# A change to a kernel

A Trainium2 kernel in raw Bass. Each change is traced through the code before it is run; then its result is given, and at the end why.

## The inputs

From the reference program:

~~~python
kernel_name = 'mk_lm_tower_d2_tok_ids256_r4_8c5da0'
~~~

The reference program's inputs, by name, type and shape:

~~~text
x: int32 [32, 512]
L0_tok_turns: float32 [50257, 4]
L0_tok_poly_coeffs: float32 [4, 5, 64]
L0_attn_Q: float32 [8, 64, 64]
L0_attn_E: float32 [8, 64, 64]
L0_ffn_gamma: float32 [64]
L0_ffn_beta: float32 [64]
L0_ffn_Wr: float32 [64, 8]
L0_ffn_br: float32 [8]
L0_ffn_W1: float32 [8, 64, 128]
L0_ffn_b1: float32 [8, 128]
L0_ffn_W2: float32 [8, 128, 64]
L0_ffn_b2: float32 [8, 64]
L1_attn_wq: float32 [1024, 64]
L1_attn_wkv: float32 [128, 64]
L1_attn_wo: float32 [64, 1024]
L1_attn_q_norm_w: float32 [64]
L1_attn_k_norm_w: float32 [64]
L1_ffn_attention_mask: float32 [8, 1, 1, 1024]
L1_ffn_wr: float32 [64, 1]
L1_ffn_br: float32 [1]
L1_ffn_w1: float32 [64, 256]
L1_ffn_b1: float32 [256]
L1_ffn_w2: float32 [256, 64]
L1_ffn_b2: float32 [64]
~~~

## The kernel

This version passes the check below. Parts that the changes do not touch are left out, as marked.

~~~python
from contextlib import ExitStack
import numpy as np
import concourse.bass as bass
# ... lines 4 to 9 stand in the diff
ACT = mybir.ActivationFunctionType
AX = mybir.AxisListType.X
P = 128
B, S, D = 32, 512, 64
NT = S // P
TURNS, DEG = 4, 5
# ... lines 16 to 18 left out
NE, HID = 8, 128
NQ = 16
NP = NQ // 2
FF = 256
FC = FF // P
KEEP = 255
EPS = 1e-5
RMS_EPS = 1.1920929e-07
NEG = -1e30
TAKEN = -3.0e38
QK = NQ + 1
VC = D + 1
BANK = 512
def wait(eng, sem, value):
    if isinstance(value, int) and value <= 0:
        return
    eng.wait_ge(sem, value)
def apart(eng, passed):
    eng.sem_inc(passed, 1)
def each(ap, n):
    return ap.unsqueeze(2).broadcast_to([ap.shape[0], ap.shape[1], n])
def flat(ap):
    return ap.rearrange("p a b -> p (a b)")
# ... lines 42 to 44 left out
def layernorm_dve(eng, b, src, cent, sq, st, dst, step, var_ready, rstd_ready, ready):
    base = LN_STEPS * b
    eng.tensor_reduce(st[:, 0, :], src, AX, ALU.add).then_inc(step, 1)
    eng.wait_ge(step, base + 1)
    eng.tensor_scalar(st[:, 1, :], st[:, 0, :], 1.0 / D, None, ALU.mult).then_inc(step, 1)
    eng.wait_ge(step, base + 2)
    eng.tensor_tensor(cent, src, each(st[:, 1, :], D), ALU.subtract).then_inc(step, 1)
    eng.wait_ge(step, base + 3)
    eng.tensor_tensor(sq, cent, cent, ALU.mult).then_inc(step, 1)
    eng.wait_ge(step, base + 4)
    eng.tensor_reduce(st[:, 2, :], sq, AX, ALU.add).then_inc(var_ready, 1)
    eng.wait_ge(rstd_ready, b + 1)
    for d in dst:
        last = eng.tensor_tensor(d, cent, each(st[:, 3, :], D), ALU.mult)
    last.then_inc(ready, 1)
def rstd_pool(eng, n, out, ssum, tmp, mhalf, width, eps, sum_ready, tmp_ready, ready, passed):
    eng.wait_ge(sum_ready, n + 1)
    apart(eng, passed)
    eng.tensor_scalar(tmp, ssum, 1.0 / width, eps, ALU.mult, ALU.add).then_inc(tmp_ready, 1)
    eng.wait_ge(tmp_ready, n + 1)
    eng.tensor_tensor(out, tmp, mhalf, ALU.pow).then_inc(ready, 1)
def batches(eng, body, first=0, last=B):
# ... lines 67 to 69 left out
def embed_attend_experts(nc, w, ids, turns, hid, psum):
    with ExitStack() as ctx:
        def sb(name, shape, dt=F32):
            return ctx.enter_context(nc.sbuf_tensor(name, shape, dt))
        def sem(name):
            return ctx.enter_context(nc.semaphore(name))
        def bank(n, lo, hi, parts=P):
# ... lines 77 to 161 left out
        passed_pool, passed_pe, passed_dve = (sem(f"s1_passed_{e}") for e in ("pool", "pe", "dve"))
# ... lines 163 to 188 left out
                pool.tensor_tensor(r, t, w["mhalf"][:, 0:NT], ALU.pow).then_inc(s_zvt, 1)
# ... lines 190 to 197 left out
                pool.tensor_tensor(t, t, w["mhalf"][:, 0:NT], ALU.pow).then_inc(s_zvt, 1)
# ... lines 199 to 211 left out
        def _(pe):
            def mm(out, lhsT, rhs, start=True, stop=True):
                return pe.matmul(out, lhsT, rhs, start=start, stop=stop)
# ... lines 215 to 226 left out
            def project(b):
                pe.wait_ge(s_r, b + 1)
                for j in range(NT):
                    last = pe.transpose(bank(0, j * P, j * P + P), r2[:, j, :, :].rearrange("p a b -> p (a b)"),
                                        w["ident"][:, :])
                last.then_inc(s_rT, 1)
                pe.wait_ge(s_rTs, b + 1)
                for p in range(HP0):
                    if p == 1:
                        wait(pe, s_Oms, NT * b)
                    if p >= 2:
                        pe.wait_ge(s_As, HP0 * b + p - 1)
                    mm(bank(1 + p % 2, 0, S), w["qw0"][:, p * P:(p + 1) * P], rT[0:D, :]).then_inc(s_A, 1)
            def attend(b, j):
# ... lines 241 to 270 left out
                dst = bank(0, 5 * D, 6 * D)
# ... lines 272 to 338 left out
        def _(act):
# ... lines 340 to 342 left out
            def project(b):
                act.wait_ge(s_rT, b + 1)
                act.copy(rT[:, :], bank(0, 0, S)).then_inc(s_rTs, 1)
                for p in range(HP0):
                    act.wait_ge(s_A, HP0 * b + p + 1)
                    act.copy(AT[:, p, :], bank(1 + p % 2, 0, S)).then_inc(s_As, 1)
# ... lines 349 to 357 left out
            def expert_input(b):
                act.wait_ge(s_zT, b + 1)
                wait(act, s_hT, NE * b)
                act.activation(xnT[:, :], bank(4, 0, S, D), ACT.Identity, bias=w["bet"][:, 0:1],
                               scale=w["gam"][:, 0:1]).then_inc(s_xn, 1)
# ... lines 363 to 399 left out
        def _(dve):
            def powers(b):
# ... lines 402 to 414 left out
                dve.tensor_scalar(tk[:, 4, :], gath[:, :], 0.0, 2.0, ALU.is_ge, ALU.mult).then_inc(s_tk, 1)
                dve.wait_ge(s_tk, base + 6)
                dve.scalar_tensor_tensor(xv[:, :, 1], tk[:, 4, :], -1.0, tk[:, 3, :], ALU.add, ALU.mult).then_inc(s_tk, 1)
                dve.wait_ge(s_tk, base + 7)
                dve.tensor_tensor(xv[:, :, 2], xv[:, :, 1], xv[:, :, 1], ALU.mult).then_inc(s_tk, 1)
                dve.wait_ge(s_tk, base + 8)
                dve.tensor_tensor(xv[:, :, 3], xv[:, :, 1], xv[:, :, 2], ALU.mult).then_inc(s_tk, 1)
                dve.tensor_tensor(xv[:, :, 4], xv[:, :, 2], xv[:, :, 2], ALU.mult).then_inc(s_xp, 1)
            def attend_input(b):
                dve.wait_ge(s_h0, b + 1)
                dve.tensor_copy(flat(h0[:, :, :]), bank(1, 0, NT * D)).then_inc(s_h0s, 1)
# ... lines 426 to 429 left out
            def attend(b, j):
# ... lines 431 to 433 left out
                dve.tensor_tensor(Om[:, j % 2, :, :], psum[:, 2 * BANK:4 * BANK].rearrange("p (h t) -> p h t", t=P),
                                  w["causal"][:, :].unsqueeze(1).broadcast_to([P, H0, P]), ALU.mult).then_inc(s_Oms, 1)
                if j >= 1:
# ... lines 437 to 439 left out
                    else:
                        dve.wait_ge(s_GE, 3 * b + j - 1)
                        dve.tensor_tensor(Gs[:, :], Gs[:, :], bank(0, 0, D, D), ALU.add).then_inc(s_Gs, 1)
            def residual(b, j):
                dve.wait_ge(s_att, NT * b + j + 1)
                dve.tensor_tensor(h1[:, j, :], h0[:, j, :], bank(0, 5 * D, 6 * D), ALU.add).then_inc(s_h1, 1)
# ... lines 446 to 450 left out
            def gate(b):
                base = GATE_STEPS * b
                dve.wait_ge(s_lg, b + 1)
                dve.tensor_tensor(lg[:, :, :], bank(4, 0, NT * NE).rearrange("p (a e) -> p a e", e=NE),
                                  w["br0"][:, :].unsqueeze(1).broadcast_to([P, NT, NE]), ALU.add).then_inc(s_gate, 1)
# ... lines 456 to 463 left out
                dve.tensor_tensor(gd[:, 0, :], top[:, :, 0], top[:, :, 1], ALU.subtract).then_inc(s_gd, 1)
# ... lines 465 to 472 left out
                dve.tensor_scalar(gd[:, 3, :], gd[:, 1, :], -0.5, 0.5, ALU.mult, ALU.add).then_inc(s_gate, 1)
                dve.wait_ge(s_gate, base + 3 + 2 * NT)
                for k in range(2):
                    dve.tensor_tensor(gw[:, 2 + k, :, :], gw[:, k, :, :], each(gd[:, 2 + k, :], NE),
                                      ALU.mult).then_inc(s_gate, 1)
                dve.wait_ge(s_gate, base + 5 + 2 * NT)
                wait(dve, s_wT, b)
                dve.tensor_tensor(wfull[:, :, :], gw[:, 2, :, :], gw[:, 3, :, :], ALU.add).then_inc(s_w, 1)
            def start_sum(b):
                dve.wait_ge(s_b2, b + 1)
                dve.tensor_tensor(flat(acc[:, :, :]), flat(h1[:, :, :]), bank(4, 2 * P, 2 * P + NT * D),
                                  ALU.add).then_inc(s_acc0, 1)
            def add_expert(b, e):
                dve.wait_ge(s_y, NE * b + e + 1)
                dve.tensor_tensor(ytmp[:, e % 2, :, :], bank(7, 0, NT * D).rearrange("p (a d) -> p a d", d=D),
                                  each(wfull[:, :, e], D), ALU.mult).then_inc(s_yt, 1)
                dve.wait_ge(s_yt, NE * b + e + 1)
                if e == 0:
                    dve.wait_ge(s_acc0, b + 1)
                else:
                    dve.wait_ge(s_acc, NE * b + e)
                dst = acc[:, :, :] if e < NE - 1 else row(hid, b)
                dve.tensor_tensor(dst, acc[:, :, :], ytmp[:, e % 2, :, :], ALU.add).then_inc(s_acc, 1)
# ... lines 496 to 501 left out
            def both(b):
# ... lines 503 to 507 left out
                for j in range(NT):
                    attend(b, j)
                    add_expert(b - 1, 2 * j)
                    residual(b, j)
# ... lines 512 to 517 left out
            start_sum(B - 1)
            for e in range(NE):
                add_expert(B - 1, e)
def windowed_attention(nc, w, hid, psum):
    with ExitStack() as ctx:
        def sb(name, shape, dt=F32):
# ... lines 524 to 555 stand in the diff
        s_sq = sem("s2_sq")
        s_ssum = sem("s2_ssum")
        s_sst = sem("s2_sst")
        s_rms = sem("s2_rms")
# ... lines 560 to 568 stand in the diff
        s_e = sem("s2_e")
        s_p = sem("s2_p")
        s_pv = sem("s2_pv")
        s_rcp = sem("s2_rcp")
        s_o = sem("s2_o")
        s_oT = sem("s2_oT")
# ... lines 575 to 699 stand in the diff
                pe.wait_ge(s_p, n + 1)
                wait(pe, s_o, n)
# ... lines 702 to 757 stand in the diff
                wait(act, s_ssum, n)
                wait(act, s_pv, NP * (n - 2))
                act.activation(sq[:, :, :], qk_ps, ACT.Square)
                act.copy(vv[:, j, 0:D], v_ps).then_inc(s_sq, 1)
# ... lines 762 to 778 stand in the diff
                    if c == 0:
# ... lines 780 to 880 stand in the diff
            return ctx.enter_context(nc.sbuf_tensor(name, shape, dt))
        def sem(name):
            return ctx.enter_context(nc.semaphore(name))
        def bank(n, lo, hi, parts=P):
            return psum[0:parts, n * BANK + lo:n * BANK + hi]
        lnc = sb("lnc3", [P, NT, D])
# ... lines 887 to 889 left out
        xT = sb("xT3", [D, S])
        gf = sb("gf", [P, FC, S])
        wcol = sb("wcol", [P, NT])
        yb = sb("yb", [P, NT, D])
        wrow = sb("wrow", [1, S])
# ... lines 895 to 898 left out
        s_x = sem("s3_x")
        s_base = sem("s3_base")
        s_xT = sem("s3_xT")
        s_xTs = sem("s3_xTs")
# ... lines 903 to 912 left out
        passed_pool, passed_pe, passed_dve = (sem(f"s3_passed_{e}") for e in ("pool", "pe", "dve"))
# ... lines 914 to 928 left out
        def _(pe):
            def transpose_x(b):
                pe.wait_ge(s_x, b + 1)
                wait(pe, s_xTs, b)
                apart(pe, passed_pe)
                for j in range(NT):
                    last = pe.transpose(bank(0, j * P, j * P + P, D), x3[:, j, :], w["ident"][:, :])
                last.then_inc(s_xT, 1)
            def feed(b):
                pe.wait_ge(s_xTs, b + 1)
# ... lines 939 to 942 left out
                pe.matmul(bank(7, 0, S, 1), w["wrf"][:, :], xT[:, :], start=True, stop=True).then_inc(s_w, 1)
                for c in range(FC):
                    wait(pe, s_g, FC * b)
                    pe.matmul(bank(1 + c, 0, S), w["w1f"][:, c * P:(c + 1) * P], xT[:, :], start=True,
                              stop=True).then_inc(s_h, 1)
            def out(b):
                pe.wait_ge(s_g, FC * b + FC)
# ... lines 950 to 966 left out
        def _(act):
            def copy_xT(b):
                act.wait_ge(s_xT, b + 1)
                wait(act, s_h, FC * b)
                act.copy(xT[:, :], bank(0, 0, S, D)).then_inc(s_xTs, 1)
            def feed(b):
                act.wait_ge(s_w, b + 1)
                wait(act, s_wall, 16 * b)
                act.activation(wrow[:, :], bank(7, 0, S, 1), ACT.Identity,
                               bias=w["brf"][0:1, 0:1]).then_inc(s_wrow, 1)
                for c in range(FC):
                    act.wait_ge(s_h, FC * b + c + 1)
                    wait(act, s_y, b)
                    act.activation(gf[:, c, :], bank(1 + c, 0, S), ACT.Gelu_apprx_tanh,
                                   bias=w["b1f"][:, c:c + 1]).then_inc(s_g, 1)
# ... lines 982 to 990 left out
        def _(dve):
            def norm(b):
                wait(dve, s_xT, b)
                layernorm_dve(dve, b, row(hid, b), lnc[:, :, :], lnq[:, :, :], lns, [x3[:, :, :]],
                              s_ln, s_var, s_rstd, s_x)
                dve.wait_ge(s_x, b + 1)
                dve.tensor_tensor(row(hid, b), row(hid, b), x3[:, :, :], ALU.add).then_inc(s_base, 1)
            def out(b):
                dve.wait_ge(s_w, b + 1)
                wait(dve, s_zw, b)
                dve.tensor_scalar(wcol[:, :], bank(6, 0, NT), w["brf"][:, 0:1], None, ALU.add).then_inc(s_wcol, 1)
                dve.wait_ge(s_y, b + 1)
                dve.tensor_tensor(yb[:, :, :], bank(5, 0, NT * D).rearrange("p (a d) -> p a d", d=D),
                                  w["b2f"][:, :].unsqueeze(1).broadcast_to([P, NT, D]), ALU.add).then_inc(s_yb, 1)
                dve.wait_ge(s_yb, b + 1)
                dve.tensor_tensor(row(zw, b), yb[:, :, :], each(wcol[:, :], D), ALU.mult).then_inc(s_zw, 1)
# ... lines 1007 to 1014 left out
def select_and_store(nc, w, hid, zw, wall, psum, out):
    OG = 4
    ROUNDS = (KEEP + 1) // 8
    with ExitStack() as ctx:
        def sb(name, shape, dt=F32):
            return ctx.enter_context(nc.sbuf_tensor(name, shape, dt))
        def sem(name):
            return ctx.enter_context(nc.semaphore(name))
# ... lines 1023 to 1029 left out
        add = sb("add", [P, 2, OG, NT, D])
# ... lines 1031 to 1040 left out
        passed_pool, passed_pe, passed_dve = (sem(f"s4_passed_{e}") for e in ("pool", "pe", "dve"))
        block = ctx.enter_context(nc.Block())
        @block.vector
        def _(dve):
# ... lines 1045 to 1065 left out
            dve.scalar_tensor_tensor(sel[:, :], work[:, :], TAKEN, drop[:, :], ALU.is_equal,
                                     ALU.subtract).then_inc(s_sel, 1)
            dve.wait_ge(s_selT, 1)
            dve.tensor_copy(selT[:, :, :].rearrange("p a b -> p (a b)"), psum[:, 0:NT * B]).then_inc(s_selTs, 1)
            dve.wait_ge(s_selTs, 1)
            for q in range(B // OG):
# ... lines 1072 to 1075 left out
                dve.tensor_tensor(add[:, q % 2, :, :, :], zw[:, rows, :, :], m, ALU.mult).then_inc(s_add, 1)
                dve.wait_ge(s_add, q + 1)
                dve.tensor_tensor(hid[:, rows, :, :], hid[:, rows, :, :], add[:, q % 2, :, :, :],
                                  ALU.add).then_inc(s_out, 1)
        @block.tensor
        def _(pe):
            pe.wait_ge(s_sel, 1)
            for j in range(NT):
                last = pe.transpose(psum[:, j * B:(j + 1) * B], sel[:, j * P:(j + 1) * P], w["ident"][0:B, 0:B])
# ... lines 1085 to 1088 left out
                sp.wait_ge(s_out, q + 1)
                sp.dma_start(out_v[:, q * OG:(q + 1) * OG, :, :].rearrange("p b j d -> p (b j) d"),
                             hid[:, q * OG:(q + 1) * OG, :, :].rearrange("p b j d -> p (b j) d")).then_inc(s_done, 16)
            sp.wait_ge(s_done, 16 * (B // OG))
SHAPES = {
    "ident": (P, [P]), "causal": (P, [P]), "wmask_f": (P, [2 * P]), "cos_t": (P, [NT, D]), "sin_t": (P, [NT, D // 2]),
# ... lines 1095 to 1102 stand in the diff
    with ExitStack() as ctx:
        def sb(name, shape, dt=F32):
            return ctx.enter_context(nc.sbuf_tensor(name, shape, dt))
        def sem(name):
            return ctx.enter_context(nc.semaphore(name))
        w = {}
        for name, (parts, free) in SHAPES.items():
            w[name] = sb("c_" + name, [parts] + free)
# ... lines 1111 to 1123 stand in the diff
                for name in SHAPES:
                    parts, free = SHAPES[name]
                    dst = w[name]
                    dst = dst[:, :] if len(free) == 1 else dst[:, :, :]
                    sp.dma_start(dst, a[name]).then_inc(s_load, 16)
            @block.vector
            def _(dve):
                dve.wait_ge(s_load, 16 * len(SHAPES))
# ... lines 1132 to 1138 stand in the diff
        select_and_store(nc, w, hid, zw, wall, psum, out)
def layouts(x):
    f = {k: np.asarray(v) for k, v in x.items()}
    t = np.arange(S, dtype=np.float32)[:, None]
    freq = np.float32(10000.0) ** (-2.0 * np.arange(D // 2, dtype=np.float32) / D)
    theta = (t * freq[None, :].astype(np.float32)).astype(np.float32)
    cos = np.cos(theta).astype(np.float32).reshape(NT, P, D // 2).transpose(1, 0, 2)
    sin = np.sin(theta).astype(np.float32).reshape(NT, P, D // 2).transpose(1, 0, 2)
    q, k = np.arange(P)[:, None], np.arange(2 * P)[None, :] - P
    b2p = np.zeros((NT, NE, NT, D), np.float32)
    for j in range(NT):
        b2p[j, :, j, :] = f["L0_ffn_b2"]
    arrays = {
        "ident": np.eye(P, dtype=np.float32),
        "causal": np.triu(np.ones((P, P), np.float32)),
        "wmask_f": np.where((k <= q) & (q - k <= P), 0.0, NEG).astype(np.float32),
        "cos_t": np.repeat(cos, 2, axis=2), "sin_t": sin, "nsin_t": -sin,
        "iota8": np.tile(np.arange(NE, dtype=np.float32), (P, 1)),
        "iota_row": np.tile(np.arange(S, dtype=np.float32), (B, 1)),
        "mhalf": np.full((P, QK), -0.5, np.float32),
        "coef": f["L0_tok_poly_coeffs"].reshape(NF, D),
        "qw0": f["L0_attn_Q"].transpose(1, 0, 2).reshape(D, H0 * D),
        "ew0": f["L0_attn_E"].transpose(2, 0, 1).reshape(D, H0 * D),
        "gam": f["L0_ffn_gamma"].reshape(D, 1), "bet": f["L0_ffn_beta"].reshape(D, 1),
# ... lines 1163 to 1172 stand in the diff
    }
    arrays = {k: np.ascontiguousarray(v) for k, v in arrays.items()}
    ids = np.ascontiguousarray(f["x"].reshape(B * NT, P).T)
    return arrays, ids, np.ascontiguousarray(f["L0_tok_turns"])
def kernel(**inputs):
    import concourse.bacc as bacc
# ... lines 1179 to 1188 left out
    out = nc.dram_tensor("out", (B, S, D), F32, kind="ExternalOutput").ap()
# ... lines 1190 to 1192 left out
~~~

## The check

Each version is built for the chip and then run in the instruction-level simulator with its race detector on. The run must end, and the outputs must be finite and agree with the reference within bounds. A version can fail by a data race, a semaphore race, a deadlock, NaN or inf, wrong values, a read of memory that it has not written, or a refusal by the build. The simulator fills memory that was never written with NaN and refuses most reads of bytes that still belong to an earlier tile.

## Change 1, to the kernel above

~~~diff
--- before.py
+++ after.py
@@ -4,6 +4,7 @@
 from concourse import mybir
 F32 = mybir.dt.float32
 BF16 = mybir.dt.bfloat16
+F16 = mybir.dt.float16
 I32 = mybir.dt.int32
 U32 = mybir.dt.uint32
 ALU = mybir.AluOpType
@@ -524,32 +525,35 @@
             return ctx.enter_context(nc.sbuf_tensor(name, shape, dt))
         def sem(name):
             return ctx.enter_context(nc.semaphore(name))
+        NPROB = 4
         lnc = sb("lnc2", [P, NT, D])
         lnq = sb("lnq2", [P, NT, D])
         lns = sb("lns2", [P, 5, NT])
         x2 = sb("x2", [P, NT, D])
-        xT = sb("xT", [D, S])
+        xs = sb("xs", [P, NT, 2, D], F16)
+        xsT = sb("xsT", [P, S], F16)
         sq = sb("sq", [P, QK, D])
         ss = sb("ss", [P, 3, QK])
         ra = sb("ra", [P, QK, D])
         rb = sb("rb", [P, QK, D])
         rc = sb("rc", [P, QK, D])
-        qn = sb("qn", [P, QK + 1, D])
-        qT = sb("qT", [P, 2, NP, P])
-        qTb = sb("qTb", [P, 2, NP, P], BF16)
-        kT = sb("kT", [P, S])
-        kTb = sb("kTb", [P, S], BF16)
+        qn = sb("qn", [P, QK, D])
+        qs = sb("qs", [P, NQ + 2, 2, D], F16)
+        qT = sb("qT", [P, 2, NQ * P], F16)
+        kT = sb("kT", [P, 2, S], F16)
         vv = sb("vv", [P, NT, VC])
         mb = sb("mb", [P, 2, NQ], BF16)
-        prob = sb("prob", [P, 2, 2, 2, P])
+        prob = sb("prob", [P, NPROB, 2, 2, P])
         rcp = sb("rcp", [P, 2, 2])
-        o = sb("o", [P, NQ, D])
+        o = sb("o", [P, 2, NQ, D])
         oT = sb("oT", [P, NP, P])
         s_ln = sem("s2_ln")
         s_var = sem("s2_var")
         s_vt = sem("s2_vt")
         s_rstd = sem("s2_rstd")
         s_x = sem("s2_x")
+        s_xh = sem("s2_xh")
+        s_xl = sem("s2_xl")
         s_xT = sem("s2_xT")
         s_xTs = sem("s2_xTs")
         s_qkv = sem("s2_qkv")
@@ -560,9 +564,10 @@
         s_rab = sem("s2_rab")
         s_rot = sem("s2_rot")
         s_qn = sem("s2_qn")
+        s_qh = sem("s2_qh")
+        s_qs = sem("s2_qs")
         s_qkT = sem("s2_qkT")
         s_qTs = sem("s2_qTs")
-        s_qTb = sem("s2_qTb")
         s_S1 = sem("s2_S1")
         s_m = sem("s2_m")
         s_ST = sem("s2_ST")
@@ -575,125 +580,128 @@
         s_oTs = sem("s2_oTs")
         s_y = sem("s2_y")
         s_h = sem("s2_h")
+        passed_pool, passed_pe = (sem(f"s2_passed_{e}") for e in ("pool", "pe"))
         proj = psum[:, 0:3 * BANK]
         qk_ps = proj[:, 0:QK * D].rearrange("p (h d) -> p h d", d=D)
         v_ps = proj[:, QK * D:(QK + 1) * D]
-        kT_ps = proj[:, 1152:1152 + P]
+        qT_ps = psum[:, 0:2 * BANK].bitcast(F16)
+        kT_ps = psum[:, 2 * BANK:2 * BANK + P].bitcast(F16)
         y_ps = proj[:, 1280:1280 + D]
         def blocks(j):
             return 2 if j > 0 else 1
-        def pair(bank):
-            return psum[:, bank * BANK:(bank + 2) * BANK].rearrange("p (h c) -> p h c", h=2)
-        def probs(j, i):
-            return prob[:, i % 2, :, :, :]
-        def tiles(eng, step, final):
-            def batch(b, last):
-                for j in range(NT):
-                    if j + 1 < NT:
-                        step(b, j, b, j + 1)
-                    elif not last:
-                        step(b, j, b + 1, 0)
-                    else:
-                        final(b, j)
-            batch(0, False)
+        def after(b, j, n):
+            if isinstance(b, int) and NT * b + j + n >= NT * B:
+                return None
+            return (b + (j + n) // NT, (j + n) % NT)
+        def tiles(eng, step):
+            for j in range(NT):
+                step(0, j)
             with eng.Fori(1, B - 1, 1) as b:
-                batch(b, False)
-            batch(B - 1, True)
-        passed_pool, passed_pe, passed_dve = (sem(f"s2_passed_{e}") for e in ("pool", "pe", "dve"))
+                for j in range(NT):
+                    step(b, j)
+            for j in range(NT):
+                step(B - 1, j)
         block = ctx.enter_context(nc.Block())
         @block.gpsimd
         def _(pool):
             def norm(b):
                 rstd_pool(pool, b, lns[:, 3, :], lns[:, 2, :], lns[:, 4, :], w["mhalf"][:, 0:NT], D, EPS,
                           s_var, s_vt, s_rstd, passed_pool)
-            def rotate(b, j):
+            def add_rotation(b, j):
                 n = NT * b + j
-                rstd_pool(pool, n, ss[:, 2, :], ss[:, 0, :], ss[:, 1, :], w["mhalf"][:, :], D, RMS_EPS,
+                pool.wait_ge(s_rab, n + 1)
+                wait(pool, s_qn, n)
+                pool.tensor_tensor(rc[:, :, :], ra[:, :, :], rb[:, :, :], ALU.add).then_inc(s_rot, 1)
+            def rms(b, j):
+                rstd_pool(pool, NT * b + j, ss[:, 2, :], ss[:, 0, :], ss[:, 1, :], w["mhalf"][:, :], D, RMS_EPS,
                           s_ssum, s_sst, s_rms, passed_pool)
-                pool.wait_ge(s_rab, n + 1)
-                pool.tensor_tensor(rc[:, :, :], ra[:, :, :], rb[:, :, :], ALU.add).then_inc(s_rot, 1)
-            def round_qk(b, j):
-                n = NT * b + j
-                pool.wait_ge(s_qTs, n + 1)
-                wait(pool, s_m, NP * (n - 1))
+            def window(b, j, i):
+                pool.wait_ge(s_e, NP * (NT * b + j) + i + 1)
                 apart(pool, passed_pool)
-                pool.tensor_copy(kTb[:, j * P:(j + 1) * P], kT[:, j * P:(j + 1) * P])
-                pool.tensor_copy(qTb[:, j % 2, :, :], qT[:, j % 2, :, :]).then_inc(s_qTb, 1)
-            def window(b, j, i):
-                n = NP * (NT * b + j) + i
-                pool.wait_ge(s_e, n + 1)
-                apart(pool, passed_pool)
-                p = probs(j, i)
+                p = prob[:, i % NPROB, :, :, :]
                 last = pool.affine_select(out=p[:, :, 0, :], in_=p[:, :, 0, :], compare_op=ALU.is_ge, fill=0.0, base=0,
                                           pattern=[[0, 2], [1, P]], channel_multiplier=-1)
                 if blocks(j) == 2:
                     last = pool.affine_select(out=p[:, :, 1, :], in_=p[:, :, 1, :], compare_op=ALU.is_ge, fill=0.0,
                                               base=0, pattern=[[0, 2], [-1, P]], channel_multiplier=1)
                 last.then_inc(s_p, 1)
-            def step(b, j, nb, nj):
-                if nj == 0:
-                    norm(nb)
-                for i in range(3):
+            def step(b, j):
+                nxt, ahead = after(b, j, 1), after(b, j, 2)
+                for i in range(NP):
                     window(b, j, i)
-                rotate(nb, nj)
-                for i in range(3, NP):
-                    window(b, j, i)
-                round_qk(nb, nj)
+                    if i == 0 and nxt is not None:
+                        rms(*nxt)
+                    if i == 6 and j == 1 and ahead is not None and after(b, j, 3) is not None:
+                        norm(after(b, j, 3)[0])
+                    if i == 7 and ahead is not None:
+                        add_rotation(*ahead)
             norm(0)
-            rotate(0, 0)
-            round_qk(0, 0)
-            tiles(pool, step, lambda b, j: [window(b, j, i) for i in range(NP)])
+            add_rotation(0, 0)
+            rms(0, 0)
+            add_rotation(0, 1)
+            tiles(pool, step)
         @block.tensor
         def _(pe):
             def mm(out, lhsT, rhs, start=True, stop=True):
                 return pe.matmul(out, lhsT, rhs, start=start, stop=stop, skip_group_check=True)
             def transpose_x(b):
-                pe.wait_ge(s_x, b + 1)
-                wait(pe, s_oTs, 2 * NT * b - 2)
+                pe.wait_ge(s_xl, b + 1)
+                wait(pe, s_qTs, NT * b)
                 apart(pe, passed_pe)
                 for j in range(NT):
-                    last = pe.transpose(proj[0:D, j * P:(j + 1) * P], x2[:, j, :], w["ident"][:, :])
+                    last = pe.transpose(psum[:, j * P // 2:(j + 1) * P // 2].bitcast(F16),
+                                        xs[:, j, :, :].rearrange("p a b -> p (a b)"), w["identh"][:, :])
                 last.then_inc(s_xT, 1)
             def project(b, j):
                 n = NT * b + j
                 pe.wait_ge(s_xTs, b + 1)
+                wait(pe, s_qTs, n)
+                t = xsT[:, j * P:(j + 1) * P]
+                for c in range(2):
+                    mm(proj[:, c * BANK:(c + 1) * BANK], t, w["wqh"][:, c * BANK:(c + 1) * BANK], True, False)
+                    mm(proj[:, c * BANK:(c + 1) * BANK], t, w["wql"][:, c * BANK:(c + 1) * BANK], False, True)
+                mm(proj[:, 2 * BANK:2 * BANK + 2 * D], t, w["wkvh"][:, :], True, False)
+                mm(proj[:, 2 * BANK:2 * BANK + 2 * D], t, w["wkvl"][:, :], False, True).then_inc(s_qkv, 1)
+            def transpose_qk(b, j):
+                n = NT * b + j
+                pe.wait_ge(s_qs, n + 1)
                 wait(pe, s_oTs, 2 * n - 2)
                 wait(pe, s_h, n - 1)
-                wait(pe, s_qTs, n)
-                t = xT[:, j * P:(j + 1) * P]
-                mm(proj[:, 0:BANK], t, w["wq1"][:, 0:BANK])
-                mm(proj[:, BANK:2 * BANK], t, w["wq1"][:, BANK:2 * BANK])
-                mm(proj[:, 2 * BANK:2 * BANK + 2 * D], t, w["wkv"][:, :]).then_inc(s_qkv, 1)
-            def transpose_qk(b, j):
-                n = NT * b + j
-                pe.wait_ge(s_qn, n + 1)
-                for i in range(NP):
-                    pe.transpose(proj[:, i * P:(i + 1) * P], flat(qn[:, 2 * i:2 * i + 2, :]), w["ident"][:, :])
-                pe.transpose(kT_ps, flat(qn[:, NQ:NQ + 2, :]), w["ident"][:, :]).then_inc(s_qkT, 1)
+                for h in range(NQ):
+                    pe.transpose(qT_ps[:, h * P:(h + 1) * P], flat(qs[:, h, :, :]), w["identh"][:, :])
+                for k in range(2):
+                    last = pe.transpose(kT_ps[:, k * P:(k + 1) * P], flat(qs[:, NQ + k, :, :]), w["identh"][:, :])
+                last.then_inc(s_qkT, 1)
             def scores(b, j, i):
                 n = NP * (NT * b + j) + i
                 if i == 0:
-                    pe.wait_ge(s_qTb, NT * b + j + 1)
-                wait(pe, s_m, n)
+                    pe.wait_ge(s_qTs, NT * b + j + 1)
+                wait(pe, s_m, n - 1)
                 keys = P * blocks(j)
-                first = P * (2 - blocks(j))
+                dst = psum[:, (3 + i % 2) * BANK:(3 + i % 2) * BANK + 2 * keys].rearrange("p (h k) -> p h k", h=2)
+                mm(dst, w["identb"][:, :],
+                   w["wmask"][:, 2 * P - keys:2 * P].unsqueeze(1).broadcast_to([P, 2, keys]), True, False)
                 for hh in range(2):
-                    dst = pair(3)[:, hh, 0:keys]
-                    c = slice(hh * D, hh * D + D)
-                    mm(dst, w["identb"][:, :], w["wmask"][:, first:2 * P], True, False)
-                    last = mm(dst, qTb[c, j % 2, i, :], kTb[c, (j + 1) * P - keys:(j + 1) * P], False, True)
+                    h = 2 * i + hh
+                    last = mm(dst[:, hh, :], qT[:, j % 2, h * P:(h + 1) * P], kT[:, 0, (j + 1) * P - keys:(j + 1) * P],
+                              False, True)
                 last.then_inc(s_S1, 1)
             def shifted(b, j, i):
                 n = NP * (NT * b + j) + i
                 pe.wait_ge(s_m, n + 1)
-                wait(pe, s_e, n)
+                wait(pe, s_e, n - 1)
                 for hh in range(2):
-                    c = slice(hh * D, hh * D + D)
-                    shift = mb[:, j % 2, 2 * i + hh:2 * i + hh + 1].broadcast_to([P, P])
-                    for k in range(blocks(j)):
-                        dst = pair(5)[:, hh, k * P:(k + 1) * P]
-                        mm(dst, kT[c, (j - k) * P:(j - k + 1) * P], qT[c, j % 2, i, :], True, False)
-                        last = mm(dst, shift, w["nidentb"][:, :], False, True)
+                    h = 2 * i + hh
+                    lo = (5 + i % 2) * BANK + hh * 2 * P
+                    nb = blocks(j)
+                    mm(psum[:, lo:lo + nb * P].rearrange("p (k t) -> p k t", t=P),
+                       mb[:, j % 2, h:h + 1].broadcast_to([P, P]),
+                       w["nidentb"][:, :].unsqueeze(1).broadcast_to([P, nb, P]), True, False)
+                    for k in range(nb):
+                        dst = psum[:, lo + k * P:lo + (k + 1) * P]
+                        for part in range(2):
+                            last = mm(dst, kT[:, part, (j - k) * P:(j - k + 1) * P], qT[:, j % 2, h * P:(h + 1) * P],
+                                      False, part == 1)
                 last.then_inc(s_ST, 1)
             def weigh(b, j, i):
                 n = NP * (NT * b + j) + i
@@ -702,56 +710,67 @@
                 for hh in range(2):
                     lo = 7 * BANK + hh * VC
                     for k in range(blocks(j)):
-                        last = mm(psum[:, lo:lo + VC], probs(j, i)[:, hh, k, :], vv[:, j - k, :], k == 0,
+                        last = mm(psum[:, lo:lo + VC], prob[:, i % NPROB, hh, k, :], vv[:, j - k, :], k == 0,
                                   k == blocks(j) - 1)
                 last.then_inc(s_pv, 1)
-            def heads(b, j, mid):
-                scores(b, j, 0)
-                for i in range(NP):
-                    if i + 1 < NP:
-                        scores(b, j, i + 1)
-                    shifted(b, j, i)
-                    if i >= 1:
-                        weigh(b, j, i - 1)
-                    if i == 5 and mid is not None:
-                        mid()
-                weigh(b, j, NP - 1)
-            def output(b, j):
+            def transpose_out(b, j):
                 n = NT * b + j
                 pe.wait_ge(s_o, NP * (n + 1))
+                wait(pe, s_rab, n + 3 if after(b, j, 2) is not None else 0)
                 for c in range(2):
                     for i in range(NP // 2):
                         h = 2 * (c * NP // 2 + i)
                         last = pe.transpose(proj[:, c * BANK + i * P:c * BANK + (i + 1) * P],
-                                            flat(o[:, h:h + 2, :]), w["ident"][:, :])
+                                            flat(o[:, j % 2, h:h + 2, :]), w["ident"][:, :])
                     last.then_inc(s_oT, 1)
+            def output(b, j):
+                n = NT * b + j
                 for c in range(2):
                     pe.wait_ge(s_oTs, 2 * n + c + 1)
                     for i in range(c * NP // 2, (c + 1) * NP // 2):
                         last = mm(y_ps, oT[:, i, :], w["wo1"][:, i, :], i == 0, i == NP - 1)
                 last.then_inc(s_y, 1)
-            def step(b, j, nb, nj):
-                n = NT * b + j
-                if nj == 0:
-                    transpose_x(nb)
-                project(nb, nj)
-                def mid():
-                    transpose_qk(nb, nj)
-                heads(b, j, mid)
-                pe.wait_ge(s_qTs, n + 2)
-                output(b, j)
-            def final(b, j):
-                heads(b, j, None)
-                output(b, j)
+            def step(b, j):
+                first = isinstance(b, int) and b == 0 and j == 0
+                nxt, ahead = after(b, j, 1), after(b, j, 2)
+                prev = (b - 1, NT - 1) if j == 0 else (b, j - 1)
+                for i in range(NP):
+                    if i + 2 < NP:
+                        scores(b, j, i + 2)
+                    elif nxt is not None:
+                        scores(*nxt, i + 2 - NP)
+                    shifted(b, j, i)
+                    if i >= 2:
+                        weigh(b, j, i - 2)
+                    elif not first:
+                        weigh(*prev, i + NP - 2)
+                    if i == 2 and not first:
+                        transpose_out(*prev)
+                    if i == 3 and not first:
+                        output(*prev)
+                    if i == 4 and nxt is not None:
+                        transpose_qk(*nxt)
+                    if i == 5 and ahead is not None:
+                        if ahead[1] == 0:
+                            transpose_x(ahead[0])
+                        project(*ahead)
             transpose_x(0)
             project(0, 0)
             transpose_qk(0, 0)
-            tiles(pe, step, final)
+            project(0, 1)
+            scores(0, 0, 0)
+            scores(0, 0, 1)
+            tiles(pe, step)
+            weigh(B - 1, NT - 1, NP - 2)
+            weigh(B - 1, NT - 1, NP - 1)
+            transpose_out(B - 1, NT - 1)
+            output(B - 1, NT - 1)
         @block.scalar
         def _(act):
             def copy_xT(b):
                 act.wait_ge(s_xT, b + 1)
-                act.copy(xT[:, :], proj[0:D, 0:S]).then_inc(s_xTs, 1)
+                wait(act, s_qkv, NT * b)
+                act.copy(xsT[:, :], psum[:, 0:S // 2].bitcast(F16)).then_inc(s_xTs, 1)
             def squares(b, j):
                 n = NT * b + j
                 act.wait_ge(s_qkv, n + 1)
@@ -762,17 +781,17 @@
             def copy_qk(b, j):
                 n = NT * b + j
                 act.wait_ge(s_qkT, n + 1)
-                act.activation(flat(qT[:, j % 2, :, :]), proj[:, 0:NP * P], ACT.Copy, scale=w["qscale"][:, 0:1])
-                act.activation(kT[:, j * P:(j + 1) * P], kT_ps, ACT.Copy, scale=w["knw"][:, 0:1]).then_inc(s_qTs, 1)
+                wait(act, s_ST, NP * (n - 1))
+                act.copy(qT[:, j % 2, :], qT_ps)
+                act.copy(kT[:, :, j * P:(j + 1) * P], kT_ps.rearrange("p (k t) -> p k t", t=P)).then_inc(s_qTs, 1)
             def exps(b, j, i):
                 n = NP * (NT * b + j) + i
                 act.wait_ge(s_ST, n + 1)
-                wait(act, s_pv, n - 1)
-                n_k = blocks(j)
-                act.activation(probs(j, i)[:, :, 0:n_k, :],
-                               pair(5)[:, :, 0:n_k * P].rearrange("p h (k t) -> p h k t", t=P),
+                wait(act, s_pv, n - NPROB + 1)
+                src = psum[:, (5 + i % 2) * BANK:(6 + i % 2) * BANK].rearrange("p (h k t) -> p h k t", h=2, t=P)
+                act.activation(prob[:, i % NPROB, :, 0:blocks(j), :], src[:, :, 0:blocks(j), :],
                                ACT.Exp).then_inc(s_e, 1)
-            def output(b, j):
+            def copy_out(b, j):
                 n = NT * b + j
                 for c in range(2):
                     act.wait_ge(s_oT, 2 * n + c + 1)
@@ -780,101 +799,142 @@
                         wait(act, s_y, n)
                     act.copy(flat(oT[:, c * NP // 2:(c + 1) * NP // 2, :]),
                              proj[:, c * BANK:(c + 1) * BANK]).then_inc(s_oTs, 1)
-            def step(b, j, nb, nj):
-                if nj == 0:
-                    copy_xT(nb)
-                squares(nb, nj)
+            def step(b, j):
+                first = isinstance(b, int) and b == 0 and j == 0
+                nxt, ahead = after(b, j, 1), after(b, j, 2)
+                prev = (b - 1, NT - 1) if j == 0 else (b, j - 1)
                 for i in range(NP):
                     exps(b, j, i)
-                    if i == 6:
-                        copy_qk(nb, nj)
-                output(b, j)
-            def final(b, j):
-                for i in range(NP):
-                    exps(b, j, i)
-                output(b, j)
+                    if i == 2 and not first:
+                        copy_out(*prev)
+                    if i == 4 and nxt is not None:
+                        copy_qk(*nxt)
+                    if i == 5 and ahead is not None:
+                        if ahead[1] == 0:
+                            copy_xT(ahead[0])
+                        squares(*ahead)
             copy_xT(0)
             squares(0, 0)
             copy_qk(0, 0)
-            tiles(act, step, final)
+            squares(0, 1)
+            tiles(act, step)
+            copy_out(B - 1, NT - 1)
         @block.vector
         def _(dve):
             def norm(b):
-                wait(dve, s_xT, b)
+                wait(dve, s_xl, b)
                 layernorm_dve(dve, b, row(hid, b), lnc[:, :, :], lnq[:, :, :], lns, [x2[:, :, :]],
                               s_ln, s_var, s_rstd, s_x)
-            def rotate(b, j):
+            def split_x(b):
+                dve.wait_ge(s_x, b + 1)
+                wait(dve, s_xT, b)
+                dve.tensor_copy(xs[:, :, 0, :], x2[:, :, :]).then_inc(s_xh, 1)
+                dve.wait_ge(s_xh, b + 1)
+                dve.tensor_tensor(xs[:, :, 1, :], x2[:, :, :], xs[:, :, 0, :], ALU.subtract).then_inc(s_xl, 1)
+            def rotate_cos(b, j):
                 n = NT * b + j
                 dve.wait_ge(s_sq, n + 1)
                 wait(dve, s_rot, n)
+                dve.tensor_tensor(ra[:, :, :], qk_ps, w["cos_t"][:, j, :].unsqueeze(1).broadcast_to([P, QK, D]),
+                                  ALU.mult)
+            def rotate_sin(b, j):
                 even = qk_ps[:, :, 0::2]
                 odd = qk_ps[:, :, 1::2]
-                dve.tensor_tensor(ra[:, :, :], qk_ps, w["cos_t"][:, j, :].unsqueeze(1).broadcast_to([P, QK, D]),
-                                  ALU.mult)
                 dve.tensor_tensor(rb[:, :, 0::2], odd, w["nsin_t"][:, j, :].unsqueeze(1).broadcast_to([P, QK, D // 2]),
                                   ALU.mult)
                 dve.tensor_tensor(rb[:, :, 1::2], even, w["sin_t"][:, j, :].unsqueeze(1).broadcast_to([P, QK, D // 2]),
                                   ALU.mult).then_inc(s_rab, 1)
+            def sum_squares(b, j):
+                n = NT * b + j
+                dve.wait_ge(s_sq, n + 1)
                 dve.tensor_reduce(ss[:, 0, :], sq[:, :, :], AX, ALU.add).then_inc(s_ssum, 1)
             def normalise(b, j):
                 n = NT * b + j
                 dve.wait_ge(s_rot, n + 1)
                 dve.wait_ge(s_rms, n + 1)
+                dve.tensor_tensor(qn[:, 0:NQ, :], rc[:, 0:NQ, :], each(ss[:, 2, 0:NQ], D), ALU.mult)
+                dve.scalar_tensor_tensor(qn[:, NQ, :], rc[:, NQ, :], ss[:, 2, NQ:QK], w["kscale"][:, :],
+                                         ALU.mult, ALU.mult).then_inc(s_qn, 1)
+            def split_high(b, j):
+                n = NT * b + j
+                dve.wait_ge(s_qn, n + 1)
                 wait(dve, s_qkT, n)
-                dve.tensor_tensor(qn[:, 0:QK, :], rc[:, :, :], each(ss[:, 2, :], D), ALU.mult)
-                dve.tensor_tensor(qn[:, QK:QK + 1, :], rc[:, NQ:QK, :], each(ss[:, 2, NQ:QK], D),
-                                  ALU.mult).then_inc(s_qn, 1)
+                dve.tensor_copy(qs[:, 0:NQ, 0, :], qn[:, 0:NQ, :])
+                dve.tensor_copy(qs[:, NQ, :, :], qn[:, NQ:QK, :].broadcast_to([P, 2, D])).then_inc(s_qh, 1)
+            def split_low(b, j):
+                n = NT * b + j
+                dve.wait_ge(s_qh, n + 1)
+                dve.tensor_tensor(qs[:, 0:NQ, 1, :], qn[:, 0:NQ, :], qs[:, 0:NQ, 0, :], ALU.subtract)
+                dve.tensor_tensor(qs[:, NQ + 1, :, :], qn[:, NQ:QK, :].broadcast_to([P, 2, D]), qs[:, NQ, :, :],
+                                  ALU.subtract).then_inc(s_qs, 1)
             def maximum(b, j, i):
                 n = NP * (NT * b + j) + i
                 dve.wait_ge(s_S1, n + 1)
                 if i == 0:
                     wait(dve, s_ST, n - NP)
-                dve.tensor_reduce(mb[:, j % 2, 2 * i:2 * i + 2],
-                                  pair(3)[:, :, 0:P * blocks(j)], AX, ALU.max).then_inc(s_m, 1)
+                src = psum[:, (3 + i % 2) * BANK:(3 + i % 2) * BANK + 2 * P * blocks(j)]
+                dve.tensor_reduce(mb[:, j % 2, 2 * i:2 * i + 2], src.rearrange("p (h k) -> p h k", h=2), AX,
+                                  ALU.max).then_inc(s_m, 1)
             def divide(b, j, i):
                 n = NP * (NT * b + j) + i
                 dve.wait_ge(s_pv, n + 1)
                 if i == 0:
-                    wait(dve, s_oT, 2 * (NT * b + j))
-                pv = psum[:, 7 * BANK:7 * BANK + 2 * VC].rearrange(
-                    "p (h c) -> p h c", c=VC)
+                    wait(dve, s_oT, 2 * (NT * b + j) - 2)
+                pv = psum[:, 7 * BANK:7 * BANK + 2 * VC].rearrange("p (h c) -> p h c", c=VC)
                 dve.reciprocal(rcp[:, i % 2, :], pv[:, :, D]).then_inc(s_rcp, 1)
                 dve.wait_ge(s_rcp, n + 1)
-                dve.tensor_tensor(o[:, 2 * i:2 * i + 2, :], pv[:, :, 0:D], each(rcp[:, i % 2, :], D),
+                dve.tensor_tensor(o[:, j % 2, 2 * i:2 * i + 2, :], pv[:, :, 0:D], each(rcp[:, i % 2, :], D),
                                   ALU.mult).then_inc(s_o, 1)
             def residual(b, j):
                 dve.wait_ge(s_y, NT * b + j + 1)
                 dst = row(hid, b)[:, j, :]
                 dve.tensor_tensor(dst, dst, y_ps, ALU.add).then_inc(s_h, 1)
-            def heads(b, j, early, mid):
-                maximum(b, j, 0)
-                maximum(b, j, 1)
-                if early is not None:
-                    early()
-                for i in range(2, NP):
-                    maximum(b, j, i)
-                    divide(b, j, i - 2)
-                    if i == 4 and mid is not None:
-                        mid()
-                divide(b, j, NP - 2)
-                divide(b, j, NP - 1)
-            def step(b, j, nb, nj):
-                if nj == 0:
-                    norm(nb)
-                def early():
-                    rotate(nb, nj)
-                def mid():
-                    normalise(nb, nj)
-                heads(b, j, early, mid)
-                residual(b, j)
-            def final(b, j):
-                heads(b, j, None, None)
-                residual(b, j)
+            def step(b, j):
+                first = isinstance(b, int) and b == 0 and j == 0
+                nxt, ahead = after(b, j, 1), after(b, j, 2)
+                prev = (b - 1, NT - 1) if j == 0 else (b, j - 1)
+                for i in range(NP):
+                    if i + 2 < NP:
+                        maximum(b, j, i + 2)
+                    elif nxt is not None:
+                        maximum(*nxt, i + 2 - NP)
+                    if i >= 2:
+                        divide(b, j, i - 2)
+                    elif not first:
+                        divide(*prev, i + NP - 2)
+                    if i == 2 and nxt is not None:
+                        normalise(*nxt)
+                    if i == 3 and nxt is not None:
+                        split_high(*nxt)
+                        split_low(*nxt)
+                    if i == 3 and not first:
+                        residual(*prev)
+                    if i == 5 and j == 1 and after(b, j, 3) is not None:
+                        norm(after(b, j, 3)[0])
+                        split_x(after(b, j, 3)[0])
+                    if i == 6 and ahead is not None:
+                        rotate_cos(*ahead)
+                    if i == 7 and ahead is not None:
+                        rotate_sin(*ahead)
+                        sum_squares(*ahead)
             dve.memset(vv[:, :, D:VC], 1.0)
             norm(0)
-            rotate(0, 0)
+            split_x(0)
+            rotate_cos(0, 0)
+            rotate_sin(0, 0)
+            sum_squares(0, 0)
             normalise(0, 0)
-            tiles(dve, step, final)
+            split_high(0, 0)
+            split_low(0, 0)
+            rotate_cos(0, 1)
+            rotate_sin(0, 1)
+            sum_squares(0, 1)
+            maximum(0, 0, 0)
+            maximum(0, 0, 1)
+            tiles(dve, step)
+            divide(B - 1, NT - 1, NP - 2)
+            divide(B - 1, NT - 1, NP - 1)
+            residual(B - 1, NT - 1)
 def feed_forward(nc, w, hid, zw, wall, w_dram, psum):
     with ExitStack() as ctx:
         def sb(name, shape, dt=F32):
@@ -1095,8 +1155,8 @@
     "nsin_t": (P, [NT, D // 2]), "iota8": (P, [NE]), "iota_row": (B, [S]), "mhalf": (P, [QK]),
     "coef": (NF, [D]), "qw0": (D, [H0 * D]), "ew0": (D, [H0 * D]), "gam": (D, [1]), "bet": (D, [1]),
     "wr0": (D, [NE]), "br0": (P, [NE]), "w1e": (D, [NE, HID]), "b1e": (P, [NE]), "w2e": (P, [NE, D]),
-    "b2p": (NT * NE, [NT, D]), "wq1": (D, [NQ * D]), "wkv": (D, [2 * D]), "wo1": (P, [NP, D]), "qnw": (P, [1]),
-    "knw": (P, [1]), "wrf": (D, [1]), "brf": (P, [1]), "w1f": (D, [FF]), "b1f": (P, [FC]), "w2f": (P, [FC, D]),
+    "b2p": (NT * NE, [NT, D]), "wq1": (P, [NQ * D]), "wkv": (P, [2 * D]), "wo1": (P, [NP, D]), "qnw": (P, [D]),
+    "knw": (P, [D]), "wrf": (D, [1]), "brf": (P, [1]), "w1f": (D, [FF]), "b1f": (P, [FC]), "w2f": (P, [FC, D]),
     "b2f": (P, [D]),
 }
 def tower(nc, a, ids, turns, out):
@@ -1111,13 +1171,18 @@
         w["identb"] = sb("identb", [P, P], BF16)
         w["nidentb"] = sb("nidentb", [P, P], BF16)
         w["wmask"] = sb("wmask", [P, 2 * P], BF16)
-        w["qscale"] = sb("qscale", [P, 1])
+        w["identh"] = sb("identh", [P, P], F16)
+        w["kscale"] = sb("kscale", [P, D])
+        for name, cols in (("wq", NQ * D), ("wkv", 2 * D)):
+            w[name + "h"] = sb(name + "h", [P, cols], F16)
+            w[name + "l"] = sb(name + "l", [P, cols], F16)
         hid = sb("hid", [P, B, NT, D])
         zw = sb("zw", [P, B, NT, D])
         wall = sb("wall", [B, S])
         w_dram = nc.dram_tensor("router_weights", (B, S), F32).ap()
         psum = ctx.enter_context(nc.psum_tensor("psum", [P, 8 * BANK], F32))
         s_load = sem("s_load")
+        s_high = sem("s_high")
         with nc.Block() as block:
             @block.sync
             def _(sp):
@@ -1132,7 +1197,14 @@
                 dve.tensor_copy(w["identb"][:, :], w["ident"][:, :])
                 dve.tensor_scalar(w["nidentb"][:, :], w["ident"][:, :], -1.0, None, ALU.mult)
                 dve.tensor_copy(w["wmask"][:, :], w["wmask_f"][:, :])
-                dve.tensor_scalar(w["qscale"][:, :], w["qnw"][:, :], float(D) ** -0.5, None, ALU.mult)
+                dve.tensor_copy(w["identh"][:, :], w["ident"][:, :])
+                dve.scalar_tensor_tensor(w["kscale"][:, :], w["qnw"][:, :], float(D) ** -0.5, w["knw"][:, :],
+                                         ALU.mult, ALU.mult)
+                dve.tensor_copy(w["wqh"][:, :], w["wq1"][:, :])
+                dve.tensor_copy(w["wkvh"][:, :], w["wkv"][:, :]).then_inc(s_high, 1)
+                dve.wait_ge(s_high, 1)
+                dve.tensor_tensor(w["wql"][:, :], w["wq1"][:, :], w["wqh"][:, :], ALU.subtract)
+                dve.tensor_tensor(w["wkvl"][:, :], w["wkv"][:, :], w["wkvh"][:, :], ALU.subtract)
         embed_attend_experts(nc, w, ids, turns, hid, psum)
         windowed_attention(nc, w, hid, psum)
         feed_forward(nc, w, hid, zw, wall, w_dram, psum)
@@ -1163,10 +1235,9 @@
         "wr0": f["L0_ffn_Wr"], "br0": np.tile(f["L0_ffn_br"], (P, 1)),
         "w1e": f["L0_ffn_W1"].transpose(1, 0, 2), "b1e": f["L0_ffn_b1"].T,
         "w2e": f["L0_ffn_W2"].transpose(1, 0, 2), "b2p": b2p.reshape(NT * NE, NT, D),
-        "wq1": f["L1_attn_wq"].T, "wkv": f["L1_attn_wkv"].T,
+        "wq1": np.tile(f["L1_attn_wq"].T, (2, 1)), "wkv": np.tile(f["L1_attn_wkv"].T, (2, 1)),
         "wo1": f["L1_attn_wo"].T.reshape(NP, P, D).transpose(1, 0, 2),
-        "qnw": np.tile(f["L1_attn_q_norm_w"], 2).reshape(P, 1),
-        "knw": np.tile(f["L1_attn_k_norm_w"], 2).reshape(P, 1),
+        "qnw": np.tile(f["L1_attn_q_norm_w"], (P, 1)), "knw": np.tile(f["L1_attn_k_norm_w"], (P, 1)),
         "wrf": f["L1_ffn_wr"], "brf": np.tile(f["L1_ffn_br"], (P, 1)),
         "w1f": f["L1_ffn_w1"], "b1f": f["L1_ffn_b1"].reshape(FC, P).T,
         "w2f": f["L1_ffn_w2"].reshape(FC, P, D).transpose(1, 0, 2), "b2f": np.tile(f["L1_ffn_b2"], (P, 1)),
~~~

### Trace

1. The diff in order.
 - Header: adds `F16`.
 - Stage 2 buffers: `xs`, `xsT`, `qs`, `qT`, `kT` become fp16; `prob` goes to 4 slots, `o` to 2; `qTb`, `kTb`, `xT` go.
 - Semaphores: adds `s_xh`, `s_xl`, `s_qh`, `s_qs`; drops `s_qTb`.
 - PSUM views: `qT_ps` in banks 0-1 and `kT_ps` in bank 2 as fp16; scores in banks 3/4, shifted scores in 5/6, `pv` in 7.
 - Schedule: `tiles`/`after`, with projection two tiles ahead and output one tile late.
 - Pool, PE, ACT and DVE steps are rewritten.
 - Constants: `identh`, `kscale`, `wqh/l`, `wkvh/l`; `wq1`, `wkv` tiled to 128 partitions; `qnw`, `knw` become rows.

2. Arithmetic. `xs` holds high in columns 0:64 and the residue in 64:128, so `xsT` rows are [hi; lo]. `wq1` is tiled twice, so `t`×`wqh` gives (hi+lo)·Wh, and `wql` adds (hi+lo)·Wl. For q, `qs[:, h]` is [qhi, qlo]; for k, `qs[:, NQ]` is [khi, khi] and `qs[:, NQ + 1]` is [klo, klo]. The two parts in `shifted` sum to q·(khi+klo). `kscale` = qnw·D^-0.5·knw is applied to k only, and the dot product equals the old one. `scores` uses part 0 only, but its maximum is just a shift that cancels in the division. Values close.

3. PSUM extents. 16 heads × 128 fp16 = 2048 fp16 = 1024 words, exactly banks 0-1. `kT_ps` covers words 1024..1151; `y_ps` 1280..1343 is disjoint. `transpose_x` at j=3 uses words 192..255. Each transpose is unit-step, even in length and word-aligned, the form that the Trainium skill's PSUM page says lands at its own addresses. Output and input are both fp16. Scores write at most 2×256 = 512 words, one bank.

4. Accumulation bits: does a head's start flag clear a live group? In `scores`, one mask matmul starts the bank and both heads add. In `shifted`, hh=1's start clears bits after hh=0's group has finished, and data stays. `project` starts each bank once. Closed.

5. Banks 0-2 at middle tile n. PE order: `transpose_out(n-1)` at i=2, `output(n-1)` at 3, `transpose_qk(n+1)` at 4, `project(n+2)` at 5.
 - `transpose_out` waits `s_rab >= n + 2`, so DVE has rotated tile n+1; `rotate_cos` waited `s_sq`, so ACT's reads, `vv` included, are over.
 - `transpose_qk(n+1)` waits `s_oTs >= 2n` and `s_h >= n`: copies and residual of n-1 are done.
 - `project(n+2)` waits `s_qTs >= n+2`: `copy_qk(n+1)` is done.
 - `transpose_x(b)` waits `s_qTs >= 4b`, met by the copy one slot earlier at j=2.
 No bank overlap survives.

6. Last tile: 127 has no `transpose_qk`, so does anything separate `output(127)` from `residual(126)` on `y_ps`? `transpose_out(127)` waits `s_o >= 1024`, from `divide(127, 7)`, which DVE issues after `residual(126)` on its strict FIFO. The `output(126)` waits on `s_oTs` cover the earlier copies. Closed.

7. Rotating banks and slots.
 - `scores` waits `s_m >= n-1`, so index n-2, the same bank, has been reduced.
 - `shifted` waits `s_e >= n-1`, likewise for banks 5/6.
 - `exps` waits `s_pv >= n-3`, freeing index n-4 of four slots.
 - `weigh` keeps `s_o >= n` on bank 7.
 - `mb[j % 2]` at i=0 waits `s_ST >= 8(t-1)`, covering tile t-2.
 - `o[j % 2]` waits `s_oT >= 2t-2`, covering t-2.

8. Larger SBUF buffers.
 - `copy_qk(m)` waits `s_ST >= 8(m-1)`: tile m-2, the last user of `qT`'s slot, is through. `kT` slot m-4 was last read by tile m-3 at the latest.
 - `vv` for m=n+2 waits `s_pv >= 8n`, so tile n-1, the last possible reader of slot n-2, is through.
 - `rc` waits `s_qn`; `ra`/`rb` wait `s_rot`; `qs` waits `s_qkT`; `xs` waits `s_xT`; `xsT` waits `s_qkv >= 4b`.
 - `ss[:, 2, :]`: `rms(n+1)` follows `add_rotation(n+1)`, which waited `s_qn >= n+1`, so `normalise(n)` is over.
 - `ss[:, 0, :]`: `sum_squares(n+2)` follows `normalise(n+1)`, which waited `s_rms >= n+2`.
 - `qn` is rewritten after `split_low` read it: `s_qs`, PE, `s_qTs`, scores and `s_S1` return to DVE in between.

9. Deadlock at start. PE transposes x(0), ACT copies, PE projects, ACT squares, DVE rotates and sums, pool adds and runs `rms(0, 0)`, DVE normalises and splits, PE transposes, ACT copies; `project(0, 1)` sees `s_qTs`=1. `rotate_cos(0, 1)` needs `s_sq`=2 and `s_rot`=1. Pool's `add_rotation(0, 1)` needs `s_rab`=2, `s_qn`=1. All are met. `scores(0,0,0)` and `(0,0,1)` need no maxima.

10. Deadlock in the middle.
 - DVE i=2 `normalise(n+1)` needs pool's `rms` at i=0, which needs `exps(n,0)` and an `s_ssum` from step n-1. Fine.
 - DVE i=3 `residual(n-1)` needs PE i=3, whose `weigh(n,1)` needs `divide(n,0)` at DVE i=2. Fine.
 - PE i=4 needs splits and residual from DVE i=3; ACT i=4 follows `exps(n,4)`, whose `shifted(n,4)` PE issues before `transpose_qk(n+1)`.
 - j=1: DVE blocks in `norm` at i=5 until pool i=6. Pool needs `exps(n,6)`, hence `shifted(n,6)`, hence maximum 6 (DVE i=4); `scores(n+1,0)` needs the same maximum and `weigh(n,3)` needs `divide(n,2)` at i=4. No cycle.
 - Pool i=7 waits for `rotate_sin(n+2)`, whose `divide(n,5)` needs only window 5.

11. Loop edges. Projections end at step 125; `after` yields None from tile 126 for `ahead`, and `norm` at j=1 in b=31 is skipped on pool and DVE alike. Symbolic b runs 1..30, so b+1 reaches 31. Each semaphore keeps one incrementing engine.

12. Constants and space. `wqh`, `wkvh` are written before `s_high`, awaited before the subtractions; `identh` and `kscale` come in the same block that `identb` already used. `scalar_tensor_tensor` has a [P,1] scalar and start partition 0 everywhere. Stage 2 is about 63 KiB over about 101 KiB shared, under 208 KiB; stage 1's total cannot be formed, and the shared growth is about 5 KiB.

13. Weighing: no fault was found. The riskiest access is `output` writing `y_ps` in bank 2 between projection and k-transposes; `pe.wait_ge(s_qs, n + 1)`, `wait(pe, s_h, n - 1)` and the `s_rab` wait close it. The version is expected to pass, with unseen builder limits on fp16 views as residual risk.

Verdict before the run: it passes the check (chance of passing: 83 in 100).

### Result

The version passed the check.

## Why change 1 passed

A near version failed with a data race:

~~~text
PsumBankConflict: PSUM bank conflict (core 0): Activation READ(psum) and the earlier PE WRITE(psum) both use PSUM bank 0, partitions 0-31, and nothing orders them: the earlier instruction is PE instruction #5178 and engine Activation is only synchronized with PE instructions through #5165.
Prior Instruction I-2526 :  PE Matmult out=[dt.float32@psum_set:[[4096, 128], [1, 512]]] in=[dt.float16@wql_set:[[1024, 128], [1, 512]], dt.float16@xsT_set+256:[[512, 128], [1, 128]]] start_tensor_calc=False stop_tensor_calc=True tile_size=(128, 128) tile_position=(0, 0) 
[cut]
~~~

From that version to this one:

~~~diff
--- before.py
+++ after.py
@@ -647,5 +647,5 @@
             def transpose_x(b):
                 pe.wait_ge(s_xl, b + 1)
-                wait(pe, s_qTs, NT * b - 1)
+                wait(pe, s_qTs, NT * b)
                 apart(pe, passed_pe)
                 for j in range(NT):
@@ -656,5 +656,5 @@
                 n = NT * b + j
                 pe.wait_ge(s_xTs, b + 1)
-                wait(pe, s_qTs, max(n - 1, 1) if isinstance(n, int) and n else n - 1)
+                wait(pe, s_qTs, n)
                 t = xsT[:, j * P:(j + 1) * P]
                 for c in range(2):
~~~

The narrowest place is banks 0-1, where PE's `project(*ahead)` follows `transpose_qk(*nxt)` while ACT's `copy_qk(*nxt)` still has to read `qT_ps`. The line that keeps it right is `wait(pe, s_qTs, n)` in `project`: at step t, n is t+2, and the count t+2 means that `copy_qk` of tile t+1 is done.

The near version asked for one less (1 for n=2). Where `ahead[1]` is not 0, nothing else on PE's path stands in (where it is 0, `project` also waits `s_xTs` for `copy_xT`, which ACT issues after `copy_qk`, and `transpose_x` is the exposed write): between the two calls `scores` waits `s_m`, `shifted` waits `s_m` and `s_e`, and `weigh` waits `s_p` and `s_o`; none needs `copy_qk(t+1)`. `scores(*nxt, 0)`, which waits `s_qTs`, comes only at i=6.

The message fits. The PE write is a `wql` matmul of 512 columns into bank 0, the second matmul of `project`, and Activation is synchronized only through an earlier PE instruction. The read is `copy_qk`'s of `qT_ps`, synchronized through `s_qkT`: the repair lengthens only waits on `s_qTs`, which `copy_qk` alone raises. The message does not name the batch; its `xsT_set+256` is the slice of j=2.

`transpose_x` had the same shortfall, NT * b - 1, and writes bank 0 too; its own conflict is not run. The deciding rule, unordered use of one PSUM bank by two engines, stands in the message and on the Trainium skill's PSUM page, which says that the hardware does not arbitrate.

The trace in hindsight. The forecast was right. Step 5 decided it: "`project(n+2)` waits `s_qTs >= n+2`: `copy_qk(n+1)` is done" is the order the near version lost, and its `transpose_x` line holds as well. Step 13 ranked `y_ps` as riskiest, while the near version broke at bank 0.

Step 12, "has a [P,1] scalar and start partition 0 everywhere": the `kscale` instruction takes the immediate `float(D) ** -0.5`; only the one in `normalise` has a [P,1] scalar. Step 12, "about 101 KiB shared": a recount gives about 98 KiB, with H0 taken as 8 from the two-bank `Om` view, and about 62 KiB, not 63, for stage 2; stage 1's total rests on left-out lines. The pass settles the doubt over fp16 views of PSUM for the build and simulator.

To carry over. When projection is moved further ahead over PSUM banks shared with transposes, recount each wait's target against the last tile whose copy must have left the bank; one count too few lets PE write while ACT reads.
